# A change to a kernel

A Trainium2 kernel in raw Bass. Each change is traced through the code before it is run; then its result is given, and at the end why.

## The inputs

From the reference program:

~~~python
kernel_name = 'mk_gps_d1_gnn_r8_88e38e'
~~~

The reference program's inputs, by name, type and shape:

~~~text
x: float32 [6250, 256]
src: int32 [200000]
dst: int32 [200000]
L0_gnn_W1: float32 [256, 128]
L0_gnn_b1: float32 [128]
L0_gnn_W2: float32 [128, 1]
L0_gnn_b2: float32 [1]
L0_mix_kln_weight: float32 [8, 1, 32]
L0_mix_kln_bias: float32 [8, 1, 32]
L0_mix_vln_weight: float32 [8, 1, 32]
L0_mix_vln_bias: float32 [8, 1, 32]
L0_ffn_router_w1: float32 [256, 128]
L0_ffn_router_b1: float32 [128]
L0_ffn_router_w2: float32 [128, 6]
L0_ffn_router_b2: float32 [6]
L0_ffn_expert_w1: float32 [6, 256, 256]
L0_ffn_expert_b1: float32 [6, 256]
L0_ffn_expert_w2: float32 [6, 256, 256]
L0_ffn_expert_b2: float32 [6, 256]
L0_ffn_expert_w3: float32 [6, 256, 256]
L0_ffn_expert_b3: float32 [6, 256]
~~~

## The kernel

This version passes the check below. Parts that the changes do not touch are left out, as marked.

~~~python
from contextlib import ExitStack
import numpy as np
import concourse.bass as bass
from concourse import mybir
ALU = mybir.AluOpType
ACT = mybir.ActivationFunctionType
AX = mybir.AxisListType
F32 = mybir.dt.float32
I32 = mybir.dt.int32
U32 = mybir.dt.uint32
P = 128
NODES, DIM = 6250, 256
EDGES = 200000
HID = 128
HEADS = 8
HEAD_DIM = DIM // HEADS
EXPERTS = 6
HALVES = DIM // P
LN_EPS = 1e-5
HEAD_EPS = 1e-5
BLOCKS = -(-NODES // P)
LAST_ROWS = NODES - (BLOCKS - 1) * P
ROW = DIM + 1
LEVELS = 18
# ... lines 25 to 37 stand in the diff
DST_MASK = 2**DST_BITS - 1
BLOCK_SHIFT = DST_BITS + 7
KEY_BASE = 0x38000000
PAD_KEY = float(np.array([KEY_BASE | (BLOCKS * P) << DST_BITS], np.int32).view(np.float32)[0])
CHUNKS = -(-EDGES // P)
GROUP = 11
GROUPS_PER_BLOCK = 3
STEPS_PER_BLOCK = GROUP * GROUPS_PER_BLOCK
STEPS = STEPS_PER_BLOCK * BLOCKS
assert STEPS >= CHUNKS + BLOCKS - 1
# ... lines 48 to 64 left out
    return level not in (TURNED, LEVELS - 1, LEVELS)
# ... lines 66 to 80 left out
def gps_layer(nc, a, out, y_table):
    with ExitStack() as ctx:
        def sb(name, shape, dt=F32):
            return ctx.enter_context(nc.sbuf_tensor(name, shape, dt))
        def sem(name):
            return ctx.enter_context(nc.semaphore(name))
        base = sb("base", [P, BLOCKS, DIM])
# ... lines 88 to 105 left out
        gathered = gath_mem[:, 0:GROUP * ROW].rearrange("p (s n) -> p s n", s=GROUP)
        onehot = sort_mem[:, :].rearrange("p (s n) -> p s n", s=STEPS_PER_BLOCK)
        used = [0]
        def early(n):
            at = used[0]
            used[0] += n
            assert used[0] <= (BLOCKS + 1) * ROW
            return acc_mem[:, at:at + n]
        def slots(t, n=2):
            return t.rearrange("p (s n) -> p s n", s=n)
        xnT = feat_mem[:, :].rearrange("p (h n) -> p h n", h=HALVES)
# ... lines 117 to 127 stand in the diff
        late = [0]
        def after(n):
            at = late[0]
            late[0] += n
            assert late[0] <= HALVES * BLOCKS * P
            return feat_mem[:, at:at + n]
        w1, w2, w3 = (after(EXPERTS * HALVES * DIM).rearrange("p (e h n) -> p e h n", e=EXPERTS, h=HALVES) for _ in range(3))
        x2, xn2, y_acc = after(DIM), after(DIM), after(DIM)
        next_T, this_T = (after(DIM).rearrange("p (h n) -> p h n", h=HALVES) for _ in range(2))
        router_hid = after(P)
        gates_T = after(P)[0:EXPERTS, :]
        h1_T, h2_T = (after(2 * DIM).rearrange("p (s h n) -> p s h n", s=2, h=HALVES) for _ in range(2))
        ident, lane, centre, ones, same_head = (sb(n, [P, P]) for n in ("ident", "lane", "centre", "ones", "same_head"))
        kv = sb("kv", [P, HALVES, P])
        gnn_w1, router_w1 = sb("gnn_w1", [P, HALVES, HID]), sb("router_w1", [P, HALVES, HID])
        gnn_w2, gnn_b1, gnn_b2, router_b1 = (sb(n, [P, 1]) for n in ("gnn_w2", "gnn_b1", "gnn_b2", "router_b1"))
        router_w2, router_b2 = sb("router_w2", [P, EXPERTS]), sb("router_b2", [1, EXPERTS])
        b1, b2 = sb("b1", [P, EXPERTS, HALVES]), sb("b2", [P, EXPERTS, HALVES])
        b3 = sb("b3", [EXPERTS, DIM])
        row_no, row_odd = sb("row_no", [P, 1], I32), sb("row_odd", [P, 1], I32)
        sign = sb("sign", [P, 2])
        bound = sb("bound", [P, BLOCKS + 1], I32)
        below = sb("below", [P, 2, BLOCKS + 1])
        cut = acc_mem[:, used[0]:used[0] + (BLOCKS + 1) * (COLS // P)].rearrange("p (b c) -> p b c", b=BLOCKS + 1)
        used[0] += (BLOCKS + 1) * (COLS // P)
        assert used[0] <= (BLOCKS + 1) * ROW
        counts = sb("counts", [BLOCKS, 8])
        chunk_w, neg_block, acc_w = (sb(n, [BLOCKS, P]) for n in ("chunk_w", "neg_block", "acc_w"))
        upto = sb("upto", [BLOCKS, BLOCKS])
        edge_no = sb("edge_no", [P, STEP_TILES])
        last_block, step_limit, late_block = (sb(n, [BLOCKS, 1]) for n in ("last_block", "step_limit", "late_block"))
        late_flag = sb("late_flag", [1, 1], I32)
# ... lines 160 to 166 stand in the diff
        exp_sum, probs, top, top_i = sb("exp_sum", [P, 2]), sb("probs", [P, 8]), sb("top", [P, 8]), sb("top_i", [P, 8], U32)
        top_f, top_w = sb("top_f", [P, 2]), sb("top_w", [P, 4])
        gate_1, gate_2, gates = (sb(n, [P, EXPERTS]) for n in ("gate_1", "gate_2", "gates"))
        turned = ctx.enter_context(nc.psum_tensor("turned", [P, COLS], F32))
        front = ctx.enter_context(nc.psum_tensor("front", [P, COLS], F32))
# ... lines 172 to 174 left out
        ps_dev = slots(bank(1))
        ps_devT = bank(1).rearrange("p (h n) -> p h n", h=HALVES)
        ps_hid = bank(2)[:, 0:2 * P]
        ps_var = bank(2)[:, 2 * P + BLOCKS:2 * P + BLOCKS + 2 * HEADS]
        ps_z = bank(3)[:, 0:HALVES * (P + 1)].rearrange("p (h n) -> p h n", h=HALVES)
        ps_logit = bank(2)[:, 2 * P:2 * P + BLOCKS]
        ps_z_row = bank(0)[:, 0:DIM].rearrange("p (h n) -> p h n", h=HALVES)
        ps_mix = [front[:, s * MIX_TILES * DIM:(s + 1) * MIX_TILES * DIM].rearrange("p (t n) -> p t n", t=MIX_TILES) for s in range(2)]
        ps_counts = bank(3)[0:BLOCKS, 0:4]
        ps_end = bank(3)[0:BLOCKS, 4:5]
        ps_sum = [turned[:, BANK * i:BANK * i + ROW] for i in range(SUM_BANKS)]
        ps_late = turned[0:1, STEPS:STEPS + 1]
        ps_h1, ps_h2 = (bank(n)[:, 0:DIM].rearrange("p (h n) -> p h n", h=HALVES) for n in range(2))
        ps_y = bank(3)[:, 0:DIM]
        ps_x2T = bank(2)[:, 0:DIM].rearrange("p (h n) -> p h n", h=HALVES)
        ps_b3 = bank(2)[:, 0:DIM]
        ps_router = bank(2)[:, DIM:DIM + P]
        ps_l = bank(2)[:, DIM:DIM + EXPERTS]
# ... lines 193 to 199 stand in the diff
            acc_row_ready pick_ready pick_used picked_ps tables_ready acc_zeroed
            idx_staged slot_free onehot_ready sum_ps sum_added
            late_ready ffn_step ffn_pass x2_var x2_std x2_norm x2T_ps x2T_ready router_ps router_ready logits_ps logit_max_ready
            exp_ready top_diff_ready top_exp_ready gates_ready gatesT_ps gatesT_ready b3_ps this_ready y_begun
            h1_ps h1_ready h2_ps h2_ready ey_ps ey_added row_stored""".split()
        S = {name: sem(name) for name in names}
# ... lines 206 to 221 stand in the diff
            return t[:, half * HALF:(half + 1) * HALF]
        block = ctx.enter_context(nc.Block())
        @block.sync
        def _(sp):
            sp.dma_start(src_in[0:LOAD_ROWS, :], a["src"].rearrange("(p c) -> p c", p=LOAD_ROWS)).then_inc(S["edges_loaded"], 16)
            sp.dma_start(dst_in[0:LOAD_ROWS, :], a["dst"].rearrange("(p c) -> p c", p=LOAD_ROWS)).then_inc(S["edges_loaded"], 16)
            sp.dma_start(base[:, 0:FULL, :], a["x"][0:FULL * P, :].rearrange("(b p) d -> p b d", p=P)).then_inc(S["x_loaded"], 16)
            sp.wait_ge(S["x_zeroed"], 1)
            sp.dma_start(base[0:LAST_ROWS, FULL, :], a["x"][FULL * P:NODES, :]).then_inc(S["x_loaded"], 16)
            sp.dma_start(gnn_w1[:, :, :], a["L0_gnn_W1"].rearrange("(h p) n -> p h n", p=P)).then_inc(S["small_loaded"], 16)
            sp.dma_start(gnn_b1[:, :], a["L0_gnn_b1"].rearrange("(p o) -> p o", o=1)).then_inc(S["small_loaded"], 16)
            sp.dma_start(gnn_w2[:, :], a["L0_gnn_W2"]).then_inc(S["small_loaded"], 16)
            sp.dma_start(gnn_b2[:, :], a["L0_gnn_b2"].partition_broadcast(P)).then_inc(S["small_loaded"], 16)
            sp.dma_start(router_w1[:, :, :], a["L0_ffn_router_w1"].rearrange("(h p) n -> p h n", p=P)).then_inc(S["small_loaded"], 16)
            sp.dma_start(router_b1[:, :], a["L0_ffn_router_b1"].rearrange("(p o) -> p o", o=1)).then_inc(S["small_loaded"], 16)
            sp.dma_start(router_w2[:, :], a["L0_ffn_router_w2"]).then_inc(S["small_loaded"], 16)
            sp.dma_start(router_b2[:, :], a["L0_ffn_router_b2"].rearrange("(o e) -> o e", o=1)).then_inc(S["small_loaded"], 16)
            sp.dma_start(b3[:, :], a["L0_ffn_expert_b3"]).then_inc(S["small_loaded"], 16)
            with nc.allow_non_contiguous_dma(reason="biases and head weights with the feature on the partition, once"):
                for bias, name in ((b1, "L0_ffn_expert_b1"), (b2, "L0_ffn_expert_b2")):
                    for h in range(HALVES):
                        sp.dma_start(bias[:, :, h], a[name][:, h * P:(h + 1) * P].rearrange("e p -> p e")).then_inc(S["small_loaded"], 16)
                for t, name in ((k_col_w, "kln_weight"), (k_col_b, "kln_bias")):
                    for h in range(HALVES):
                        rows = a["L0_mix_" + name].rearrange("g o c -> (g o c)")[h * P:(h + 1) * P]
                        sp.dma_start(t[:, h:h + 1], rows.rearrange("(p o) -> p o", o=1)).then_inc(S["ln_loaded"], 16)
# ... lines 248 to 261 stand in the diff
                    sp.dma_start(w[:, e, :, :], a[name][e].rearrange("(h p) n -> p h n", p=P)).then_inc(S["weights_loaded"], 16)
            def store_all(first):
                with sp.Fori(0, FULL) as b:
                    sp.wait_ge(S["ey_added"], 1 + EXPERTS * (first + b + 1))
                    sp.dma_start(out[bass.ds(b * P, P), :], y_acc).then_inc(S["row_stored"], 16)
                sp.wait_ge(S["ey_added"], 1 + EXPERTS * (first + BLOCKS))
                sp.dma_start(out[FULL * P:NODES, :], y_acc[0:LAST_ROWS, :]).then_inc(S["row_stored"], 16)
                sp.wait_ge(S["row_stored"], 1 + 16 * (first + BLOCKS))
            store_all(0)
            with sp.If(sp.value_load(late_flag[:, :], min_val=0, max_val=1)):
                store_all(BLOCKS)
        @block.gpsimd
        def _(pool):
            nc.gpsimd.memset(base[:, FULL, :], 0.0).then_inc(S["x_zeroed"], 1)
            nc.gpsimd.iota(row_no[:, :], pattern=[[0, 1]], base=0, channel_multiplier=1).then_inc(S["consts"], 1)
            nc.gpsimd.iota(bound[:, :], pattern=[[1, BLOCKS + 1]], base=0, channel_multiplier=0).then_inc(S["consts"], 1)
# ... lines 278 to 281 left out
            nc.gpsimd.iota(step_limit[:, :], pattern=[[0, 1]], base=STEPS_PER_BLOCK + NORM_AT + 1, channel_multiplier=STEPS_PER_BLOCK,
                           allow_small_or_imprecise_dtypes=True).then_inc(S["pool_step"], 1)
            nc.gpsimd.memset(dst_ahead[:, STEPS:TABLE].bitcast(F32), 0.0).then_inc(S["consts"], 1)
            nc.gpsimd.memset(rel_ahead[:, STEPS:TABLE], 0.0).then_inc(S["consts"], 1)
            nc.gpsimd.memset(ln_eps[:, :], LN_EPS).then_inc(S["consts"], 1)
            nc.gpsimd.memset(ones[:, :], 1.0).then_inc(S["consts"], 1)
            nc.gpsimd.memset(neg_block[:, :], -float(P)).then_inc(S["consts"], 1)
            nc.gpsimd.memset(acc_w[:, :], float(ROW)).then_inc(S["consts"], 1)
# ... lines 290 to 295 stand in the diff
                           allow_small_or_imprecise_dtypes=True).then_inc(S["consts"], 1)
            nc.gpsimd.iota(edge_no[:, :], pattern=[[P, STEP_TILES]], base=0, channel_multiplier=1,
                           allow_small_or_imprecise_dtypes=True).then_inc(S["consts"], 1)
            nc.gpsimd.iota(step_no, pattern=[[1, STEPS]], base=0, channel_multiplier=0,
                           allow_small_or_imprecise_dtypes=True).then_inc(S["consts"], 1)
            pool.wait_ge(S["pool_step"], 6)
            nc.gpsimd.affine_select(out=ident[:, :], in_=ident[:, :], compare_op=ALU.not_equal, fill=1.0, base=0,
                                    pattern=[[-1, P]], channel_multiplier=1).then_inc(S["consts"], 1)
            nc.gpsimd.affine_select(out=upto[:, :], in_=upto[:, :], compare_op=ALU.is_ge, fill=0.0, base=0,
                                    pattern=[[1, BLOCKS]], channel_multiplier=-1).then_inc(S["consts"], 1)
            nc.gpsimd.affine_select(out=last_block[:, :], in_=last_block[:, :], compare_op=ALU.not_equal, fill=1.0,
                                    base=-(BLOCKS - 1), pattern=[[0, 1]], channel_multiplier=1).then_inc(S["pool_step"], 1)
            nc.gpsimd.affine_select(out=step_limit[:, :], in_=step_limit[:, :], compare_op=ALU.not_equal, fill=float(2 * STEPS),
                                    base=-(BLOCKS - 1), pattern=[[0, 1]], channel_multiplier=1).then_inc(S["pool_step"], 1)
            pool.wait_ge(S["consts"], N_CONSTS - 1)
            pool.wait_ge(S["pool_step"], 8)
            for h in range(P // HEAD_DIM):
                part = slice(h * HEAD_DIM, (h + 1) * HEAD_DIM)
                nc.gpsimd.memset(same_head[part, part], 1.0).then_inc(S["pool_step"], 1)
                nc.gpsimd.memset(head_mean[part, h:h + 1], 1.0 / (HEAD_DIM - 1)).then_inc(S["pool_step"], 1)
            n = 8 + 2 * (P // HEAD_DIM)
            pool.wait_ge(S["pool_step"], n)
            nc.gpsimd.tensor_scalar(centre[:, :], same_head[:, :], -1.0 / HEAD_DIM, None, ALU.mult).then_inc(S["pool_step"], 1)
            pool.wait_ge(S["pool_step"], n + 1)
            nc.gpsimd.tensor_tensor(centre[:, :], centre[:, :], ident[:, :], ALU.add).then_inc(S["consts"], 1)
            pool.nop().then_inc(S["zed_ready"], 1)
            pool.wait_ge(S["x_stats_ready"], BLOCKS)
            nc.gpsimd.tensor_scalar(x_bias, x_mean_var[:, :, 1], LN_EPS, None, ALU.add).then_inc(S["pool_step"], 1)
            pool.wait_ge(S["pool_step"], n + 2)
            nc.gpsimd.tensor_tensor(x_rstd, x_bias, minus_half[:, :], ALU.pow).then_inc(S["pool_step"], 1)
            pool.wait_ge(S["pool_step"], n + 3)
            nc.gpsimd.tensor_tensor(x_bias, x_mean_var[:, :, 0], x_rstd, ALU.mult).then_inc(S["pool_step"], 1)
            pool.wait_ge(S["pool_step"], n + 4)
            nc.gpsimd.tensor_scalar(x_bias, x_bias, -1.0, None, ALU.mult).then_inc(S["x_norm"], 1)
            n += 4
# ... lines 331 to 345 stand in the diff
            n += SPREAD_LINKS * (PAIRS + 1)
            pool.wait_ge(S["gate_ready"], 1)
            nc.gpsimd.tensor_tensor(y_scale, x_rstd, gate, ALU.mult).then_inc(S["y_params"], 1)
            nc.gpsimd.tensor_tensor(y_bias, x_bias, gate, ALU.mult).then_inc(S["y_params"], 1)
            pool.wait_ge(S["ln_loaded"], 16 * N_MIX_LOADS)
            pool.wait_ge(S["z_copied"], 2)
            for h in range(HALVES):
                last = nc.gpsimd.tensor_scalar(diag_sum[:, h, :], ident[:, :], z_sum[:, h:h + 1], None, ALU.mult)
                last.then_inc(S["diag_ready"], 1)
            nc.gpsimd.tensor_tensor(kw_sum, k_col_w, z_sum, ALU.mult).then_inc(S["pool_step"], 1)
            nc.gpsimd.tensor_tensor(kv_a, kv_a, v_row_w, ALU.mult).then_inc(S["pool_step"], 1)
            nc.gpsimd.tensor_scalar(kv_b, v_row_b, float(NODES), None, ALU.mult).then_inc(S["pool_step"], 1)
            pool.wait_ge(S["z_row_ready"], 1)
            nc.gpsimd.tensor_tensor(z_row, z_row, v_row_w, ALU.mult).then_inc(S["pool_step"], 1)
            pool.wait_ge(S["pool_step"], n + 4)
            nc.gpsimd.tensor_tensor(kv_b, kv_b, z_row, ALU.add).then_inc(S["pool_step"], 1)
            pool.wait_ge(S["pool_step"], n + 5)
            for h in range(HALVES):
                nc.gpsimd.tensor_scalar(kv_a[:, h, :], kv_a[:, h, :], k_col_w[:, h:h + 1], None, ALU.mult).then_inc(S["pool_step"], 1)
                nc.gpsimd.tensor_scalar(kv_b[:, h, :], kv_b[:, h, :], k_col_b[:, h:h + 1], None, ALU.mult).then_inc(S["pool_step"], 1)
                nc.gpsimd.tensor_scalar(z_row[:, h, :], v_row_b[:, h, :], kw_sum[:, h:h + 1], None, ALU.mult).then_inc(S["pool_step"], 1)
            pool.wait_ge(S["pool_step"], n + 5 + 3 * HALVES)
            nc.gpsimd.tensor_tensor(kv_a, kv_a, kv_b, ALU.add).then_inc(S["pool_step"], 1)
            pool.wait_ge(S["pool_step"], n + 6 + 3 * HALVES)
            nc.gpsimd.tensor_tensor(kv_a, kv_a, z_row, ALU.add).then_inc(S["pool_step"], 1)
            pool.wait_ge(S["pool_step"], n + 7 + 3 * HALVES)
            nc.gpsimd.tensor_tensor(kv_a, kv_a, same_head[:, :].unsqueeze(1).broadcast_to([P, HALVES, P]),
                                    ALU.mult).then_inc(S["pool_step"], 1)
            pool.wait_ge(S["pool_step"], n + 8 + 3 * HALVES)
            nc.gpsimd.tensor_scalar(kv_a, kv_a, 1.0 / NODES, None, ALU.mult).then_inc(S["pool_step"], 1)
# ... lines 376 to 398 stand in the diff
            with nc.gpsimd.Fori(0, BLOCKS) as i:
                for g in range(GROUPS_PER_BLOCK):
                    pool.wait_ge(S["idx_staged"], GROUPS_PER_BLOCK * i + g + 1)
                    for start, end in RUNS:
                        pool.wait_ge(S["sum_ps"], STEPS_PER_BLOCK * i + g * GROUP + end + STEPS_PER_BLOCK - GROUP)
                        pool.nop().then_inc(S["slot_free"], 1)
                        for slot in range(start, end):
                            j = g * GROUP + slot
                            nc.gpsimd.indirect_dma_start(
                                out=gathered[:, slot, :], out_offset=None, in_=y_table,
# ... lines 409 to 416 stand in the diff
            act.wait_ge(S["x_loaded"], 32)
            act.wait_ge(S["x_norm"], 1)
            def norm(u, tiles):
                act.wait_ge(S["xT_ps"], u)
                for s in range(tiles):
                    act.wait_ge(S["x_norm"], 1)
                    nc.scalar.activation(xs[:, s, :], base[:, 2 * u + s, :], ACT.Identity, bias=x_bias[:, bass.ds(2 * u + s, 1)],
                                         scale=x_rstd[:, bass.ds(2 * u + s, 1)]).then_inc(S["xs_ready"], 1)
            def keep_turned(u, tiles):
                act.wait_ge(S["xT_ps"], u + 1)
                act.wait_ge(S["dev_ps"], u)
                act.wait_ge(S["xT_filed"], u)
                nc.scalar.activation(xsT[:, :, 0:tiles * P], ps_xT[:, :, 0:tiles * P], ACT.Copy).then_inc(S["xT_ready"], 1)
            def file_turned(u, tiles):
                act.wait_ge(S["xT_ready"], u + 1)
                act.wait_ge(S["x_norm"], 1)
                nc.scalar.activation(xnT[:, :, bass.ds(2 * P * u, tiles * P)], xsT[:, :, 0:tiles * P], ACT.Copy).then_inc(S["xT_filed"], 1)
            def front_round(u):
                tiles, next_tiles, far_tiles = (2 if not isinstance(u, int) or u + k < PAIRS else 1 for k in range(3))
                act.wait_ge(S["devT_ps"], u + 1)
                act.wait_ge(S["var_ps"], u)
                nc.scalar.activation(sqT[:, :, 0:tiles * P], ps_devT[:, :, 0:tiles * P], ACT.Square).then_inc(S["square_ready"], 1)
                act.wait_ge(S["hid_ps"], u + 1)
                nc.scalar.activation(hid[:, 0:tiles * P], ps_hid[:, 0:tiles * P], ACT.Relu, bias=gnn_b1[:, 0:1]).then_inc(S["hid_ready"], 1)
                following = not isinstance(u, int) or u + 1 <= PAIRS
                if following:
                    keep_turned(u + 1, next_tiles)
                act.wait_ge(S["dev_ps"], u + 1)
# ... lines 445 to 451 stand in the diff
                    file_turned(u + 1, next_tiles)
            norm(0, 2)
            keep_turned(0, 2)
            norm(1, 2)
            file_turned(0, 2)
            front_round(0)
# ... lines 458 to 475 stand in the diff
                d = distance(bit)
                for half in range(2):
                    act.wait_ge(half_turned[half], turns_before(level, bit))
                    if d == HALF:
                        if half == 1:
                            nc.scalar.activation(half_view(into, 1), half_view(turned, 1), ACT.Copy).then_inc(upper_copied[1], 1)
                        else:
                            act.nop().then_inc(upper_copied[0], 1)
# ... lines 484 to 503 stand in the diff
            act.wait_ge(S["steps_ps"], 2)
            act.wait_ge(S["chunk_ready"], 1)
            nc.scalar.activation(step_acc, front[0:1, 0:STEPS], ACT.Copy).then_inc(S["acc_row_ready"], 1)
            act.wait_ge(S["picked_ps"], 1)
            nc.scalar.activation(step_rel, front[:, 0:STEPS], ACT.Copy).then_inc(S["tables_ready"], 1)
            def stage(i, g):
                at = slice(g * GROUP, (g + 1) * GROUP)
                act.wait_ge(S["sum_ps"], STEPS_PER_BLOCK * i + GROUP * (g + 1))
                act.wait_ge(S["tables_ready"], 3)
                nc.scalar.activation(step_idx[:, at], dst_ahead[:, bass.ds(STEPS_PER_BLOCK * i + GROUP * g, GROUP)],
                                     ACT.Copy).then_inc(S["idx_staged"], 1)
            def relu(m, slot, ps_done, ps, sb_t, bias, ready):
                act.wait_ge(ps_done, m + 1)
                for h in range(HALVES):
                    nc.scalar.activation(sb_t[:, slot % 2, h, :], ps[:, h, :], ACT.Relu, bias=bias[:, slot, h:h + 1]).then_inc(ready, 1)
# ... lines 519 to 567 left out
        def _(pe):
            pe.nop().then_inc(S["z_summed"], 1)
            pe.nop().then_inc(S["sum_ps"], STEPS_PER_BLOCK)
            pe.wait_ge(S["consts"], N_CONSTS)
            pe.wait_ge(S["small_loaded"], 16 * N_SMALL)
            pe.wait_ge(S["z_zeroed"], 1)
            def turn_rows(u, tiles):
                pe.wait_ge(S["xs_ready"], 2 * u + tiles)
                pe.wait_ge(S["xT_ready"], u)
                for s in range(tiles):
                    for h in range(HALVES):
                        last = nc.tensor.transpose(ps_xT[:, h, s * P:(s + 1) * P], xs[:, s, h * P:(h + 1) * P], ident[:, :])
                last.then_inc(S["xT_ps"], 1)
            def sum_z(u, tiles):
# ... lines 582 to 590 stand in the diff
                width = tiles * P
                if not isinstance(u, int) or u + 1 <= PAIRS:
                    turn_rows(u + 1, next_tiles)
                pe.wait_ge(S["xT_ready"], u + 1)
                pe.wait_ge(S["dev_ready"], u)
# ... lines 596 to 602 stand in the diff
                pe.wait_ge(S["square_ready"], u + 1)
                for s in range(tiles):
                    for h in range(HALVES):
# ... lines 606 to 613 stand in the diff
                    nc.tensor.matmul(ps_logit[:, bass.ds(2 * u + s, 1)], hid[:, s * P:(s + 1) * P], gnn_w2[:, :], start=True, stop=True)
                    for h in range(HALVES):
                        at = s * HEADS + h * heads
# ... lines 617 to 629 stand in the diff
                    nc.tensor.matmul(ps_z_row[:, h, :], ones[:, :], diag_sum[:, h, :], start=True, stop=True).then_inc(S["z_row_ps"], 1)
            def mix(batch):
                if batch == 0:
                    pe.wait_ge(S["kv_final"], 1)
                if batch >= 2:
                    pe.wait_ge(S["mix_done"], batch - 1)
                for t in range(batch * MIX_TILES, min(batch * MIX_TILES + MIX_TILES, BLOCKS)):
                    sums = ps_mix[batch % 2][:, t % MIX_TILES, :]
                    nc.tensor.matmul(sums, ident[:, :], base[:, t, :], start=True, stop=False)
                    for h in range(HALVES):
                        last = nc.tensor.matmul(sums[:, h * P:(h + 1) * P], xnT[:, h, t * P:(t + 1) * P], kv[:, h, :],
                                                start=False, stop=(h == 1))
                last.then_inc(S["mix_ps"], 1)
            def turn(level, bit):
                held = keys[exchanges_before(level, bit) % 2]
                for half in range(2):
                    pe.wait_ge(sorted_half[half], instructions_before(level, bit))
# ... lines 647 to 666 stand in the diff
            last.then_inc(S["counts_ps"], 1)
# ... lines 668 to 674 stand in the diff
                    last = nc.tensor.matmul(ps[:, at:to], w[:, :], past_block[:, at:to], start=True, stop=True)
                last.then_inc(S["steps_ps"], 1)
            pe.wait_ge(S["edges_ready"], 2)
            pe.wait_ge(S["chunk_ready"], 1)
            pe.wait_ge(S["acc_row_ready"], 1)
            picks = 0
            for tile in range(STEP_TILES):
                at, to = tile * P, min(tile * P + P, STEPS)
                sources = [c for c in (tile - 1, tile) if c >= 0]
                for c in sources:
                    chosen = pick[:, picks % PICKS, 0:to - at]
                    picks += 1
                    pe.wait_ge(S["pick_ready"], picks)
                    nc.tensor.matmul(turned[:, at:to], dst_of_edge[:, c * P:c * P + P], chosen, start=(c == sources[0]), stop=(c == tile))
# ... lines 689 to 702 left out
            def first_layer(n, e):
# ... lines 704 to 707 left out
                for o in range(HALVES):
                    for h in range(HALVES):
                        last = nc.tensor.matmul(ps_h1[:, o, :], w1[:, e, h, o * P:(o + 1) * P], this_T[:, h, :],
                                                start=(h == 0), stop=(h == 1))
                last.then_inc(S["h1_ps"], 1)
            def second_layer(m, e):
                pe.wait_ge(S["h2_ready"], HALVES * m + HALVES)
                pe.wait_ge(S["h1_ready"], HALVES * m + 2 * HALVES)
                for o in range(HALVES):
                    for h in range(HALVES):
                        last = nc.tensor.matmul(ps_h2[:, o, :], w2[:, e, h, o * P:(o + 1) * P], h1_T[:, e % 2, h, :],
                                                start=(h == 0), stop=(h == 1))
                last.then_inc(S["h2_ps"], 1)
            def third_layer(m, e):
                pe.wait_ge(S["ey_added"], m + 1)
                pe.wait_ge(S["h2_ready"], HALVES * m + 2 * HALVES)
                for h in range(HALVES):
                    last = nc.tensor.matmul(ps_y, h2_T[:, e % 2, h, :], w3[:, e, h, :], start=(h == 0), stop=(h == 1))
                last.then_inc(S["ey_ps"], 1)
            def pe_round(i, n, steps, experts, lead):
                for j in range(STEPS_PER_BLOCK):
# ... lines 729 to 742 left out
                    if lead and j == TURN_AT:
                        pe.wait_ge(S["x2_norm"], n + 2)
                        pe.wait_ge(S["y_begun"], n + 1)
                        for h in range(HALVES):
                            last = nc.tensor.transpose(ps_x2T[:, h, :], xn2[:, h * P:(h + 1) * P], ident[:, :])
                        last.then_inc(S["x2T_ps"], 1)
                    if lead and j == ROUTER_AT:
                        pe.wait_ge(S["x2T_ready"], n + 2)
                        for h in range(HALVES):
                            last = nc.tensor.matmul(ps_router, router_w1[:, h, :], next_T[:, h, :], start=(h == 0), stop=(h == 1))
# ... lines 753 to 771 left out
        def _(dve):
# ... lines 773 to 802 left out
            def exchange(level, bit, half):
# ... lines 804 to 828 left out
                for t, op in ((0, ALU.min), (1, ALU.max)):
                    if bit == level - 1:
                        last = nc.vector.scalar_tensor_tensor(o[:, :, t, :], sides[1 - r], -1.0, sides[r], ALU.mult, op)
                    else:
                        last = nc.vector.tensor_tensor(o[:, :, t, :], sides[0], sides[1], op)
# ... lines 834 to 852 left out
                nc.vector.tensor_tensor(cut, keys_at, limits, ALU.is_lt).then_inc(S["below_ready"], 1)
                dve.wait_ge(S["below_ready"], 2 * n + 1)
                nc.vector.tensor_reduce(below[:, n, :], cut, AX.X, ALU.add).then_inc(S["below_ready"], 1)
# ... lines 856 to 874 left out
            for tile in range(STEP_TILES):
                at, to = tile * P, min(tile * P + P, STEPS)
# ... lines 877 to 894 left out
            def add_sums(i, j):
                at = STEPS_PER_BLOCK * i + j
# ... lines 897 to 901 left out
            def normalise(n, b, steps, piece):
                links = FFN_LINKS * n + piece
# ... lines 904 to 929 left out
            def route(n, j):
                links = FFN_LINKS * n + N_NORM
# ... lines 932 to 1008 left out
def kernel(**inputs):
# ... lines 1010 to 1018 left out
    y_table = nc.dram_tensor("gated_rows", (BLOCKS * P, ROW), F32, kind="Internal").ap()
# ... lines 1020 to 1022 left out
~~~

## The check

Each version is built for the chip and then run in the instruction-level simulator with its race detector on. The run must end, and the outputs must be finite and agree with the reference within bounds. A version can fail by a data race, a semaphore race, a deadlock, NaN or inf, wrong values, a read of memory that it has not written, or a refusal by the build. The simulator fills memory that was never written with NaN and refuses most reads of bytes that still belong to an earlier tile.

## Change 1, to the kernel above

~~~diff
--- before.py
+++ after.py
@@ -25,13 +25,15 @@
 COLS = 2**LEVELS // P
 HALF = COLS // 2
 TURNED = 7
-FRONT_FIRST = (1, 11)
-FRONT_AT = {8: (11, 14), 9: (14, 17), 10: (17, 20), 11: (20, 22)}
-FRONT_END = 12
-MIX_LEVELS = (15, 16, 17)
+FRONT_FIRST = (1, 7)
+FRONT_AT = {(8, 6): (7, 9), (9, 6): (9, 11), (10, 6): (11, 13), (11, 10): (13, 14), (11, 6): (14, 16), (12, 11): (16, 17),
+            (12, 6): (17, 19), (13, 12): (19, 20), (13, 6): (20, 22)}
+FRONT_END = ((14, 13), (14, 6), (15, 14))
+GATED_AT = {(15, 6): (0, 16), (16, 15): (16, 32), (16, 6): (32, 49)}
+MIX_AT = {(16, 6): (0, 2), (17, 16): (2, 5), (17, 6): (5, 8), (18, 17): (8, 11), (18, 6): (11, 13)}
 MIX_TILES = 4
 MIX_BATCHES = -(-BLOCKS // MIX_TILES)
-Y_TILES = 4
+Y_SLOTS = 4
 LOAD_ROWS = 125
 LOAD_COLS = EDGES // LOAD_ROWS
 DST_BITS = 13
@@ -117,11 +119,12 @@
         x_stats = early(6 * BLOCKS).rearrange("p (b n) -> p b n", n=6)
         x_mean_var = early(2 * BLOCKS).rearrange("p (b n) -> p b n", n=2)
         x_rstd, x_bias, gate, y_scale, y_bias = (early(BLOCKS) for _ in range(5))
-        xs, dev, zed = (slots(early(2 * DIM)) for _ in range(3))
+        xs, dev = (slots(early(2 * DIM)) for _ in range(2))
+        zed = early(2 * HALVES * (P + 1)).rearrange("p (k n) -> p k n", n=P + 1)
         xsT, sqT = (early(2 * DIM).rearrange("p (h n) -> p h n", h=HALVES) for _ in range(2))
         hid = early(2 * P)
-        y_out = early(2 * Y_TILES * ROW).rearrange("p (s t n) -> p s t n", s=2, t=Y_TILES)
-        std, std_eps, over_std = (early(2 * HEADS) for _ in range(3))
+        y_out = slots(early(Y_SLOTS * ROW), Y_SLOTS)
+        var, std, std_eps, over_std = (early(2 * HEADS) for _ in range(4))
         k_col_w, k_col_b, z_sum, kw_sum = (early(HALVES) for _ in range(4))
         v_row_w, v_row_b, z_row, kv_a, kv_b = (early(DIM).rearrange("p (h n) -> p h n", h=HALVES) for _ in range(5))
         diag_sum = early(DIM).rearrange("p (h n) -> p h n", h=HALVES)
@@ -160,7 +163,7 @@
         ln_eps = sb("ln_eps", [P, 1])
         step_idx = sb("step_idx", [P, STEPS_PER_BLOCK], U32)
         minus_half = sb("minus_half", [P, BLOCKS])
-        minus_one, head_eps = (sb(n, [P, 2 * HEADS]) for n in ("minus_one", "head_eps"))
+        minus_one, half_power, head_eps = (sb(n, [P, 2 * HEADS]) for n in ("minus_one", "half_power", "head_eps"))
         head_mean = sb("head_mean", [P, P // HEAD_DIM])
         den, stats, mean_var = sb("den", [P, 2]), sb("stats", [P, 6]), sb("mean_var", [P, 2])
         rstd, logit_max, exp_l = sb("rstd", [P, 2]), sb("logit_max", [P, 1]), sb("exp_l", [P, EXPERTS])
@@ -193,7 +196,7 @@
         ps_gates_T = bank(2)[0:EXPERTS, DIM + P:DIM + 2 * P]
         names = """x_loaded x_zeroed edges_loaded small_loaded ln_loaded consts weights_loaded
             key_step pool_step act_step x_stat x_stats_ready x_norm
-            xs_ready xT_ps xT_ready xT_filed devT_ps square_ready hid_ps hid_ready dev_ps dev_ready var_ps std_ready zed_ready
+            xs_ready xT_ps xT_ready xT_filed devT_ps square_ready hid_ps hid_ready dev_ps dev_ready var_ps var_ready zed_ready
             z_summed z_zeroed z_copied diag_ready z_row_ps z_row_ready kv_final gate_ready y_params y_ready
             mix_ps mix_done
             fields_ready edges_ready below_ready counts_ps counts_ready ends_ps past_ready steps_ps chunk_ready
@@ -206,16 +209,14 @@
         sorted_half = [sem("sorted_half0"), sem("sorted_half1")]
         half_turned = [sem("half_turned0"), sem("half_turned1")]
         upper_copied = [sem("upper_copied0"), sem("upper_copied1")]
-        y_stored = [sem(f"y_stored{s}") for s in range(2)]
+        y_stored = [sem(f"y_stored{s}") for s in range(Y_SLOTS)]
         rows_in = [sem(f"rows_in{i}") for i in range(GROUP)]
-        N_CONSTS = 18
-        SPREAD_LINKS = 2
+        N_CONSTS = 20
+        SPREAD_LINKS = 3
         N_SMALL = 13
         N_MIX_LOADS = 6
         FULL = BLOCKS - 1
         PAIRS = FULL // 2
-        Y_PAIRS = FULL // (2 * Y_TILES)
-        assert 2 * Y_TILES * Y_PAIRS == FULL
         N_NORM, N_ROUTE = 5, 10
         FFN_LINKS = N_NORM + N_ROUTE
         def half_view(t, half):
@@ -248,14 +249,12 @@
             for t, name in ((v_row_w, "vln_weight"), (v_row_b, "vln_bias")):
                 sp.dma_start(t.rearrange("p h n -> p (h n)"),
                              a["L0_mix_" + name].rearrange("g o c -> (g o c)").partition_broadcast(P)).then_inc(S["ln_loaded"], 16)
-            rows = Y_TILES * P
-            with sp.Fori(0, Y_PAIRS) as i:
-                for s in range(2):
-                    sp.wait_ge(S["y_ready"], 2 * i + s + 1)
-                    sp.dma_start(y_table[bass.ds((2 * i + s) * rows, rows), :].rearrange("(t p) n -> p t n", p=P),
-                                 y_out[:, s, :, :]).then_inc(y_stored[s], 16)
-            sp.wait_ge(S["y_ready"], 2 * Y_PAIRS + 1)
-            sp.dma_start(y_table[FULL * P:BLOCKS * P, :], y_out[:, 0, 0, :]).then_inc(y_stored[0], 16)
+            with sp.Fori(0, FULL // Y_SLOTS) as i:
+                for s in range(Y_SLOTS):
+                    sp.wait_ge(S["y_ready"], Y_SLOTS * i + s + 1)
+                    sp.dma_start(y_table[bass.ds((Y_SLOTS * i + s) * P, P), :], y_out[:, s, :]).then_inc(y_stored[s], 16)
+            sp.wait_ge(S["y_ready"], BLOCKS)
+            sp.dma_start(y_table[FULL * P:BLOCKS * P, :], y_out[:, 0, :]).then_inc(y_stored[0], 16)
             sp.wait_ge(S["mix_done"], MIX_BATCHES)
             for w, name in ((w1, "L0_ffn_expert_w1"), (w2, "L0_ffn_expert_w2"), (w3, "L0_ffn_expert_w3")):
                 for e in range(EXPERTS):
@@ -290,6 +289,8 @@
             nc.gpsimd.memset(probs[:, :], -1.0).then_inc(S["consts"], 1)
             nc.gpsimd.memset(minus_half[:, :], -0.5).then_inc(S["consts"], 1)
             nc.gpsimd.memset(minus_one[:, :], -1.0).then_inc(S["consts"], 1)
+            nc.gpsimd.memset(half_power[:, :], 0.5).then_inc(S["consts"], 1)
+            nc.gpsimd.memset(zed, 1.0).then_inc(S["consts"], 1)
             nc.gpsimd.memset(head_mean[:, :], 0.0).then_inc(S["pool_step"], 1)
             nc.gpsimd.memset(head_eps[:, :], HEAD_EPS).then_inc(S["consts"], 1)
             nc.gpsimd.iota(lane[:, :], pattern=[[1, P]], base=0, channel_multiplier=0,
@@ -331,15 +332,19 @@
             def spread(u, tiles, first):
                 links = first + SPREAD_LINKS * u
                 heads = tiles * HEADS
-                by_head = [v[:, 0:tiles, :].rearrange("p s (h c) -> p (s h) c", c=HEAD_DIM) for v in (dev, zed)]
-                pool.wait_ge(S["std_ready"], u + 1)
+                halves = HALVES * tiles
+                of, to = (v.rearrange("p k (h c) -> p k h c", c=HEAD_DIM)
+                          for v in (dev[:, 0:tiles, :].rearrange("p s (h n) -> p (s h) n", n=P), zed[:, 0:halves, 0:P]))
+                by = over_std[:, 0:heads].rearrange("p (k h) -> p k h", k=halves).unsqueeze(3).broadcast_to([P, halves, P // HEAD_DIM, HEAD_DIM])
+                pool.wait_ge(S["var_ready"], u + 1)
+                nc.gpsimd.tensor_tensor(std[:, 0:heads], var[:, 0:heads], half_power[:, 0:heads], ALU.pow).then_inc(S["pool_step"], 1)
+                pool.wait_ge(S["pool_step"], links + 1)
                 nc.gpsimd.tensor_tensor(std_eps[:, 0:heads], std[:, 0:heads], head_eps[:, 0:heads], ALU.add).then_inc(S["pool_step"], 1)
-                pool.wait_ge(S["pool_step"], links + 1)
+                pool.wait_ge(S["pool_step"], links + 2)
                 nc.gpsimd.tensor_tensor(over_std[:, 0:heads], std_eps[:, 0:heads], minus_one[:, 0:heads], ALU.pow).then_inc(S["pool_step"], 1)
-                pool.wait_ge(S["pool_step"], links + 2)
+                pool.wait_ge(S["pool_step"], links + 3)
                 pool.wait_ge(S["z_summed"], u + 1)
-                nc.gpsimd.tensor_tensor(by_head[1], by_head[0], over_std[:, 0:heads].unsqueeze(2).broadcast_to([P, heads, HEAD_DIM]),
-                                        ALU.mult).then_inc(S["zed_ready"], 1)
+                nc.gpsimd.tensor_tensor(to, of, by, ALU.mult).then_inc(S["zed_ready"], 1)
             with nc.gpsimd.Fori(0, PAIRS) as u:
                 spread(u, 2, n)
             spread(PAIRS, 1, n)
@@ -376,23 +381,8 @@
             pool.wait_ge(S["pool_step"], n + 9 + 3 * HALVES)
             nc.gpsimd.tensor_tensor(kv[:, :, :], kv_a, ident[:, :].unsqueeze(1).broadcast_to([P, HALVES, P]),
                                     ALU.add).then_inc(S["kv_final"], 1)
-            def gated(at, s, tiles, sets, rounds, first):
-                links = first + 2 * sets
-                rows = y_out[:, s, 0:tiles, 0:DIM]
-                scale, shift = (v[:, bass.ds(at, tiles)].unsqueeze(2).broadcast_to([P, tiles, DIM]) for v in (y_scale, y_bias))
-                pool.wait_ge(y_stored[s], 1 + 16 * rounds)
-                nc.gpsimd.tensor_tensor(rows, base[:, bass.ds(at, tiles), :], scale, ALU.mult).then_inc(S["pool_step"], 1)
-                nc.gpsimd.tensor_copy(y_out[:, s, 0:tiles, DIM:ROW], gate[:, bass.ds(at, tiles)].unsqueeze(2)).then_inc(S["pool_step"], 1)
-                pool.wait_ge(S["pool_step"], links + 2)
-                nc.gpsimd.tensor_tensor(rows, rows, shift, ALU.add).then_inc(S["y_ready"], 1)
-            pool.wait_ge(S["y_params"], 2)
-            n += 9 + 3 * HALVES
-            with nc.gpsimd.Fori(0, Y_PAIRS) as i:
-                for s in range(2):
-                    gated((2 * i + s) * Y_TILES, s, Y_TILES, 2 * i + s, i, n)
-            gated(FULL, 0, 1, 2 * Y_PAIRS, Y_PAIRS, n)
-            for s in range(2):
-                pool.wait_ge(y_stored[s], 1 + 16 * (Y_PAIRS + (s == 0)))
+            for s in range(Y_SLOTS):
+                pool.wait_ge(y_stored[s], 16 * (FULL // Y_SLOTS + (s == 0)))
             pool.wait_ge(S["mix_done"], MIX_BATCHES)
             pool.wait_ge(S["below_ready"], 4)
             nc.gpsimd.memset(acc_mem[:, :], 0.0).then_inc(S["acc_zeroed"], 1)
@@ -409,8 +399,6 @@
                                 in_offset=bass.IndirectOffsetOnAxis(ap=step_idx[:, j:j + 1], axis=0)).then_inc(rows_in[slot], 16)
         @block.scalar
         def _(act):
-            for s in range(2):
-                act.nop().then_inc(y_stored[s], 1)
             act.nop().then_inc(S["h1_ready"], HALVES)
             act.nop().then_inc(S["h2_ready"], HALVES)
             act.wait_ge(S["small_loaded"], 16 * N_SMALL)
@@ -445,7 +433,7 @@
                 act.wait_ge(S["zed_ready"], u + 1)
                 nc.scalar.activation(dev[:, 0:tiles, :], ps_dev[:, 0:tiles, :], ACT.Copy).then_inc(S["dev_ready"], 1)
                 act.wait_ge(S["var_ps"], u + 1)
-                nc.scalar.activation(std[:, 0:tiles * HEADS], ps_var[:, 0:tiles * HEADS], ACT.Sqrt).then_inc(S["std_ready"], 1)
+                nc.scalar.activation(var[:, 0:tiles * HEADS], ps_var[:, 0:tiles * HEADS], ACT.Copy).then_inc(S["var_ready"], 1)
                 if not isinstance(u, int) or u + 2 <= PAIRS:
                     norm(u + 2, far_tiles)
                 if following:
@@ -458,18 +446,23 @@
             with nc.scalar.Fori(*FRONT_FIRST) as u:
                 front_round(u)
             def finish_front():
-                for u in range(PAIRS - 2, PAIRS + 1):
-                    front_round(u)
                 act.wait_ge(S["z_summed"], 1 + PAIRS + 1)
                 nc.scalar.activation(kv_a, ps_z[:, :, 0:P], ACT.Copy).then_inc(S["z_copied"], 1)
                 nc.scalar.activation(z_sum, ps_z[:, :, P], ACT.Copy).then_inc(S["z_copied"], 1)
                 nc.scalar.activation(gate, ps_logit, ACT.Sigmoid, bias=gnn_b2[:, 0:1]).then_inc(S["gate_ready"], 1)
                 act.wait_ge(S["z_row_ps"], HALVES)
                 nc.scalar.activation(z_row, ps_z_row, ACT.Copy).then_inc(S["z_row_ready"], 1)
+            def gated(t):
+                s = t % Y_SLOTS
+                act.wait_ge(S["y_params"], 2)
+                if t >= Y_SLOTS:
+                    act.wait_ge(y_stored[s], 16 * (t // Y_SLOTS))
+                nc.scalar.activation(y_out[:, s, 0:DIM], base[:, t, :], ACT.Identity, bias=y_bias[:, t:t + 1], scale=y_scale[:, t:t + 1])
+                nc.scalar.activation(y_out[:, s, DIM:ROW], gate[:, t:t + 1], ACT.Copy).then_inc(S["y_ready"], 1)
             def keep_mixed(batch):
                 at, to = batch * MIX_TILES, min(batch * MIX_TILES + MIX_TILES, BLOCKS)
                 act.wait_ge(S["mix_ps"], batch + 1)
-                act.wait_ge(S["y_ready"], -(-to // Y_TILES))
+                act.wait_ge(S["y_ready"], to)
                 nc.scalar.activation(base[:, at:to, :], ps_mix[batch % 2][:, 0:to - at, :], ACT.Copy).then_inc(S["mix_done"], 1)
             def copy_upper(level, bit):
                 into = keys[exchanges_before(level, bit) % 2]
@@ -484,20 +477,20 @@
                         continue
                     pairs_in, pairs_out = (half_view(t, half).rearrange("p (g t d) -> p g t d", t=2, d=d) for t in (turned, into))
                     nc.scalar.activation(pairs_out[:, :, 1, :], pairs_in[:, :, 1, :], ACT.Copy).then_inc(upper_copied[half], 1)
-            mixed = 0
             for level in range(TURNED + 1, LEVELS + 1):
                 for bit in (level - 1, TURNED - 1):
                     copy_upper(level, bit)
-                    if level in MIX_LEVELS:
-                        keep_mixed(mixed)
-                        keep_mixed(mixed + 1)
-                        mixed += 2
-                if level in FRONT_AT:
-                    with nc.scalar.Fori(*FRONT_AT[level]) as u:
-                        front_round(u)
-                if level == FRONT_END:
-                    finish_front()
-            keep_mixed(mixed)
+                    if (level, bit) in FRONT_AT:
+                        with nc.scalar.Fori(*FRONT_AT[level, bit]) as u:
+                            front_round(u)
+                    if (level, bit) in FRONT_END:
+                        front_round(PAIRS - 2 + FRONT_END.index((level, bit)))
+                    if (level, bit) == FRONT_END[-1]:
+                        finish_front()
+                    for t in range(*GATED_AT.get((level, bit), (0, 0))):
+                        gated(t)
+                    for batch in range(*MIX_AT.get((level, bit), (0, 0))):
+                        keep_mixed(batch)
             for n, t in enumerate((dst_of_edge, src_of_edge)):
                 act.wait_ge(S["fields_ready"], n + 1)
                 nc.scalar.activation(t, t.bitcast(I32), ACT.Copy).then_inc(S["edges_ready"], 1)
@@ -582,9 +575,8 @@
                 pe.wait_ge(S["zed_ready"], 1 + u + 1)
                 for s in range(tiles):
                     for h in range(HALVES):
-                        part = zed[:, s, h * P:(h + 1) * P]
-                        nc.tensor.matmul(ps_z[:, h, 0:P], part, part, start=False, stop=False, skip_group_check=True)
-                        last = nc.tensor.matmul(ps_z[:, h, P:P + 1], part, ones[:, 0:1], start=False, stop=False, skip_group_check=True)
+                        part = zed[:, HALVES * s + h, :]
+                        last = nc.tensor.matmul(ps_z[:, h, :], part[:, 0:P], part, start=False, stop=False, skip_group_check=True)
                 last.then_inc(S["z_summed"], 1)
             def front_round(u):
                 tiles, next_tiles = (2 if not isinstance(u, int) or u + k < PAIRS else 1 for k in range(2))
@@ -596,7 +588,7 @@
                 for h in range(HALVES):
                     last = nc.tensor.matmul(ps_devT[:, h, 0:width], centre[:, :], xsT[:, h, 0:width], start=True, stop=True)
                 last.then_inc(S["devT_ps"], 1)
-                pe.wait_ge(S["std_ready"], u)
+                pe.wait_ge(S["var_ready"], u)
                 for h in range(HALVES):
                     last = nc.tensor.matmul(ps_hid[:, 0:width], gnn_w1[:, h, :], xsT[:, h, 0:width], start=(h == 0), stop=(h == 1))
                 last.then_inc(S["hid_ps"], 1)
@@ -606,8 +598,6 @@
                         last = nc.tensor.matmul(ps_dev[:, s, h * P:(h + 1) * P], xsT[:, h, s * P:(s + 1) * P], centre[:, :],
                                                 start=True, stop=True)
                 last.then_inc(S["dev_ps"], 1)
-                if not isinstance(u, int) or u:
-                    sum_z(u - 1, 2)
                 pe.wait_ge(S["hid_ready"], u + 1)
                 heads = P // HEAD_DIM
                 for s in range(tiles):
@@ -617,13 +607,13 @@
                         last = nc.tensor.matmul(ps_var[:, at:at + heads], sqT[:, h, s * P:(s + 1) * P], head_mean[:, :], start=True,
                                                 stop=True)
                 last.then_inc(S["var_ps"], 1)
+                if not isinstance(u, int) or u:
+                    sum_z(u - 1, 2)
             turn_rows(0, 2)
             front_round(0)
             with nc.tensor.Fori(*FRONT_FIRST) as u:
                 front_round(u)
             def finish_front():
-                for u in range(PAIRS - 2, PAIRS + 1):
-                    front_round(u)
                 sum_z(PAIRS, 1)
                 pe.wait_ge(S["diag_ready"], HALVES)
                 for h in range(HALVES):
@@ -647,20 +637,19 @@
                     for at in range(half * HALF, (half + 1) * HALF, P):
                         last = nc.tensor.transpose(turned[:, at:at + P], held[:, at:at + P], ident[:, :])
                     last.then_inc(half_turned[half], 1)
-            mixed = 0
             for level in range(TURNED + 1, LEVELS + 1):
                 for bit in (level - 1, TURNED - 1):
                     turn(level, bit)
-                    if level in MIX_LEVELS:
-                        mix(mixed)
-                        mix(mixed + 1)
-                        mixed += 2
-                if level in FRONT_AT:
-                    with nc.tensor.Fori(*FRONT_AT[level]) as u:
-                        front_round(u)
-                if level == FRONT_END:
-                    finish_front()
-            mix(mixed)
+                    if (level, bit) in FRONT_AT:
+                        with nc.tensor.Fori(*FRONT_AT[level, bit]) as u:
+                            front_round(u)
+                    if (level, bit) in FRONT_END:
+                        front_round(PAIRS - 2 + FRONT_END.index((level, bit)))
+                    if (level, bit) == FRONT_END[-1]:
+                        finish_front()
+                    for batch in range(*MIX_AT.get((level, bit), (0, 0))):
+                        mix(batch)
+            pe.wait_ge(S["mix_done"], MIX_BATCHES)
             pe.wait_ge(S["below_ready"], 4)
             for n, (which, at) in enumerate(((0, 0), (0, 1), (1, 1))):
                 last = nc.tensor.matmul(ps_counts[:, n:n + 1], below[:, which, at:at + BLOCKS], ones[:, 0:1], start=True, stop=True)
@@ -668,7 +657,6 @@
             pe.wait_ge(S["counts_ready"], 2)
             nc.tensor.matmul(ps_end, upto[:, :], counts[:, 4:5], start=True, stop=True).then_inc(S["ends_ps"], 1)
             pe.wait_ge(S["past_ready"], 2)
-            pe.wait_ge(S["mix_done"], MIX_BATCHES)
             for ps, w in ((turned, chunk_w), (front, acc_w)):
                 for at in range(0, STEPS, BANK):
                     to = min(at + BANK, STEPS)
~~~

### Trace

1. Hunks in order.
 - Schedule constants: FRONT_FIRST, FRONT_AT, FRONT_END, GATED_AT, MIX_AT, and Y_SLOTS = 4.
 - `zed` becomes [P,4,129], `y_out` becomes [P,4,257], and `var` is added, all in acc_mem.
 - `half_power` is a new SBUF tensor.
 - `std_ready` becomes `var_ready`; `y_stored` goes from 2 to 4 semaphores; N_CONSTS 18→20; SPREAD_LINKS 2→3.
 - SP stores one tile per DMA.
 - Pool gets two more memsets, a square root by pow in `spread`, and loses `gated`.
 - ACT drops the `y_stored` nops, copies the variance, and gains `gated`, with new placement of rounds.
 - PE makes 129-column sums, moves `sum_z` later, has new placement, and waits for `mix_done` earlier.

2. Sizes. BLOCKS = 49, FULL = 48, PAIRS = 24, MIX_BATCHES = 13. In acc_mem `zed` grows by 4 floats, `var` adds 16 and `y_out` drops from 2056 to 1028, so the region shrinks against the assert. `half_power` adds 64 bytes per partition and two semaphores are added; growth is small.

3. Do the schedules cover each round once? Round 0, Fori 1..6, then 7-8, 9-10, 11-12, 13, 14-15, 16, 17-18, 19, 20-21, then 22, 23, 24 from `PAIRS - 2 + FRONT_END.index(...)`. Every key is (level, level-1) or (level, 6), so every key is reached. In a Fori the tile counts are 2; the last such u is 21, with u+2 = 23 still a full pair. Round 22 gets far_tiles = 1 for pair 24. Gated tiles are 0-15, 16-31, 32-48; mix batches are 0-1, 2-4, 5-7, 8-10, 11-12. All are complete, and PE and ACT use the same tables.

4. Consts. Two increments are added (`half_power`, `zed`), matching 20. Pool waits for `N_CONSTS - 1` = 19 before its last const, `centre`. That wait also puts the `zed` memset before every `spread`.

5. Pool link count. Before `spread`, pool_step reaches 16, then the centre product and three x links give 20, and n = 20. Trip u = 0 increments to 21, 22, 23 and waits at links+1, +2, +3. Trip 12 starts at 56; the last, u = 24, starts at 92 and ends at 95. `n += 3*25` gives 95, and the next wait, n+4, counts four operations. The removed `gated` links were last, and no printed later wait uses pool_step.

6. Could `over_std` or `std` be overwritten while trip u-1 still multiplies? Pool waits `var_ready` ≥ u+1. ACT gives that after `act.wait_ge(S["zed_ready"], u + 1)`, and with the initial nop this means spread u-1 has finished. The same wait protects `var` and `dev`.

7. Shapes in `spread`. For tiles = 2, halves = 4: `dev` merges strides 256 and 128 into four groups of 128; `zed` has strides 129, 32, 1; `by` is [P,4,4,32] with step 0 last. That is three free dimensions, within the three 3-D patterns the Trainium skill gives for the two-tensor form. The head index on PE is `at = s * HEADS + h * heads` = 4(2s+h), agreeing with k = 2s+h. For tiles = 1 it is [P,2,4,32]. All operands are in SBUF, so Pool may touch them.

8. Values. The variance is a sum of squares times positive weights, so the base of pow 0.5 is not negative. A zero padding row gives 0, then 1e-5, then 1e5, times zero deviations: 0. The results stay finite and match the old Sqrt path.

9. PE `sum_z`. Operands: `part[:, 0:P]` stationary [128,128], `part` moving [128,129], output `ps_z[:, h, :]` 129 columns. Two halves fill 258 columns of bank 3, within one bank. Who writes column 128 of `zed`? Only the memset to 1.0; `spread` writes `0:P`. So z_sum is the column sum. With `start=False` the region is zeroed beforehand (`z_zeroed`). The Trainium skill (PSUM) says a seed of zero is right whether the bit is set or clear.

10. Does moving `sum_z` after `var_ps` lock? Round u: PE issues the variance matmuls, then waits `zed_ready` ≥ u+1+1-1 for spread u-1. That spread needs `z_summed` ≥ u, which came from round u-1. ACT round u needs that same spread and `var_ps` u+1, already issued. For u = 24, `sum_z(23,2)` precedes spread 24's need of `z_summed` 25; then `sum_z(24,1)` waits `zed_ready` 26. There is no cycle.

11. PSUM banks. ACT reads `ps_var` in bank 2; PE next writes bank 2 after `pe.wait_ge(S["var_ready"], u)`. The moved matmuls write only bank 3. Sorting turns use `turned`, apart from `front`. Batch 0 waits `kv_final`, which follows `z_row_ready` and thus the reads of `ps_z` and `ps_logit`.

12. Mix progress. At (17,16) PE does batches 2, 3, 4; batch 4 needs mix_done 3, from ACT's `keep_mixed(2)` at the same place, which needs only mix_ps 3 and y_ready 12, already at 49. At (18,6) batch 12 needs mix_done 11, given at (18,17) by batch 10. The earlier `pe.wait_ge(S["mix_done"], MIX_BATCHES)` comes after mix(12), so ACT can satisfy it, and it now guards bank 3 before `ps_counts`.

13. Does ACT's `gated` race with the stores? t = 0..3: no wait, slots fresh. t = 4: y_stored[0] ≥ 16. t = 27: slot 3, ≥ 96, six stores. t = 48: slot 0, ≥ 192, twelve stores. SP trip i = 0 waits y_ready 1..4, the last trip 45..48, the tail 49. Pool waits 208 for slot 0 and 192 for the others. Each slot has at most one DMA in flight, so no partial counts mix. The removed nops match the removed `1 +`.

14. The first activation in `gated` has no increment; does the second cover it? Both run on ScalarE, whose queue the Trainium skill calls strict FIFO, with engine-attached updates firing on completion. So y_ready covers the 256 columns too, and `act.wait_ge(S["y_ready"], to)` covers the read of `base` before `keep_mixed` overwrites it.

15. Operands of `gated`: scale and bias [P,1] from Pool after `y_params` ≥ 2, which follow `gate_ready`. finish_front runs at (15,14), before the first `gated` at (15,6). The table gets (x·rstd + bias)·gate plus the gate in column 256, as before. All are SBUF.

16. Reuse. acc_mem is cleared by Pool after all stores, mix_done and below_ready, so no late `y_out`, `gate` or `y_scale` read is left. The expert weights still wait for mix_done before filling feat_mem. The gathers follow the `y_stored` waits on Pool. DVE lines are partly left out and unchanged; the printed uses of `std_ready` are all replaced.

17. Weighing. No fault was found. The riskiest new access is ACT's write of `y_out` with only the second activation signalling, closed by `16 * (t // Y_SLOTS)` on one side and the in-order queue before `y_ready` on the other. Next is the persistent ones column in `zed`, closed by the consts wait. The forecast is a pass, with remaining doubt on left-out DVE lines and the detector's view of the unsignalled activation.

Verdict before the run: it passes the check (chance of passing: 86 in 100).

### Result

The version passed the check.

## Why change 1 passed

A near version failed with a data race:

~~~text
PsumBankConflict: PSUM bank conflict (core 0): PE WRITE(front) and the earlier Activation READ(front) both use PSUM bank 7, partitions 0-31, and nothing orders them: the earlier instruction is Activation instruction #356 and engine PE is only synchronized with Activation instructions through #355.
Prior Instruction I-1560 : ACT Activation wait:S[y_ready]>=48 out=[dt.float32@base_set+11264:[[12544, 128], [1, 1024]]] in=[dt.float32@front_set+1024:[[2048, 128], [1, 1024]], 0, 1, 0] func=ActivationFunctionType.Copy  update:S[mix_done]++1
[cut]
~~~

From that version to this one:

~~~diff
--- before.py
+++ after.py
@@ -650,4 +650,5 @@
                     for batch in range(*MIX_AT.get((level, bit), (0, 0))):
                         mix(batch)
+            pe.wait_ge(S["mix_done"], MIX_BATCHES)
             pe.wait_ge(S["below_ready"], 4)
             for n, (which, at) in enumerate(((0, 0), (0, 1), (1, 1))):
@@ -657,5 +658,4 @@
             nc.tensor.matmul(ps_end, upto[:, :], counts[:, 4:5], start=True, stop=True).then_inc(S["ends_ps"], 1)
             pe.wait_ge(S["past_ready"], 2)
-            pe.wait_ge(S["mix_done"], MIX_BATCHES)
             for ps, w in ((turned, chunk_w), (front, acc_w)):
                 for at in range(0, STEPS, BANK):
~~~

The weakest place is bank 3 of `front`. `MIX_AT` now puts batches 11 and 12 at (18, 6), the last sorting turn. `keep_mixed(11)` reads `ps_mix[1]`, columns 1024 to 2047 of `front`, two banks of which the second also holds `ps_counts`. After `mix(12)`, which writes only bank 0 of `front`, PE's next matmul writes `ps_counts`. Inside `mix(12)` the wait is `mix_done` ≥ 11, which covers only batches 0 to 10. `below_ready` comes from DVE and nothing printed ties it to that ACT read. `pe.wait_ge(S["mix_done"], MIX_BATCHES)`, now ahead of the counts, requires 13.

In the near version this wait stood after `ps_end`. Its message names the ACT read at `front_set+1024` with `y_ready` ≥ 48, which is batch 11 (tiles 44 to 47), PSUM bank 7, synchronised only through #355. The printed part does not name the PE instruction, but between `mix(12)` and the late wait PE writes `front` only in `ps_counts` and `ps_end`, both in its bank 3, and `ps_counts` comes first.

The older kernel had the late wait too. There batch 11 sat at level 17, so ACT's later level-18 `copy_upper`, then likely DVE's exchanges (left out), ordered it before `below_ready`.

The rule is from the message and the Trainium skill on PSUM: a TensorE write and a ScalarE read of one bank and quadrant must be ordered.

The trace in hindsight. The forecast was right. Step 12 decided it: the earlier wait "now guards bank 3 before `ps_counts`". It did not say that batch 11 is the read at risk, nor that moving it behind the last turn removed its former order, and step 17 ranked other accesses as riskiest. Step 7 took a Vector engine pattern limit for a Pool instruction, a guess that the build bears out. Step 9's zeroing and step 16's DVE part rested on left-out lines. The pass settles the doubts on the DVE lines and on the unsignalled first activation in `gated` for the checker; a chip run is not run.

To carry over. When PSUM evacuations move behind the last handshake that used to follow them, list every later TensorE write to those banks and check that the wait before the first of them covers the last evacuation of each bank.
